# Edge products by 64-row half: packed first matmuls, per-tile weight layouts, and a rotated order of vector components

A Trainium2 kernel in raw Bass, reviewed for correctness before it was run.

## The reference

~~~python
import numpy as np
import jax
import jax.numpy as jnp
def _softmax(x, axis=-1):
    return jax.nn.softmax(x, axis=axis)
def _gelu(x):
    return jax.nn.gelu(x, approximate=True)
def _silu(x):
    return jax.nn.silu(x)
def _sigmoid(x):
    return jax.nn.sigmoid(x)
def _layernorm(x, axis=-1, eps=1e-05):
    m = jnp.mean(x, axis=axis, keepdims=True)
    v = jnp.var(x, axis=axis, keepdims=True)
    return (x - m) / jnp.sqrt(v + eps)
def _scatter_add(tgt, idx, src, axis=0):
    return tgt.at[idx].add(src)
def _segment_sum(src, seg, n):
    return jax.ops.segment_sum(src, seg, n)
kernel_name = 'mk_gnn_resnorm_d1_gnn_r32_7b1ed2'
def setup_inputs(seed: int=0):
    np.random.seed(seed)
    _w = jnp.asarray
    def _rec_inputs():
        import jax
        import jax.numpy as jnp
        _gk = jax.random.key(seed)
        x = -0.0005121 + 1.001 * jax.random.normal(jax.random.fold_in(_gk, 1), (50000, 160), jnp.float32)
        src = jax.random.randint(jax.random.fold_in(_gk, 2), (50000,), 0, 50000, jnp.int32)
        dst = jax.random.randint(jax.random.fold_in(_gk, 3), (50000,), 0, 50000, jnp.int32)
        _o = jnp.argsort(dst, stable=True)
        src = src[_o]
        dst = dst[_o]
        edge_attr_16 = -0.000191324 + 0.999809 * jax.random.normal(jax.random.fold_in(_gk, 12), (50000, 16), jnp.float32)
        edge_attr_4 = 0.000126197 + 0.999763 * jax.random.normal(jax.random.fold_in(_gk, 13), (50000, 4), jnp.float32)
        node_vec1 = jax.random.uniform(jax.random.fold_in(_gk, 14), (50000, 1), jnp.float32, 0.0, 1)
        return (x, src, dst, edge_attr_16, edge_attr_4, node_vec1)
    x, src, dst, edge_attr_16, edge_attr_4, node_vec1 = _rec_inputs()
    def _L0_gnn_setup():
        import jax, jax.numpy as jnp
        import numpy as np
        N = 625
        E = 10000
        MUL0 = 64
        MUL1 = 32
        FC_IN = 16
        FC_H = 64
        WNUM = 192
        key = jax.random.key(seed)
        ks = jax.random.split(key, 16)
        return {'x': jax.random.normal(ks[0], (N, MUL0 + 3 * MUL1), jnp.float32), 'node_attr': jnp.ones((N, 1), jnp.float32), 'edge_scalars': jax.random.normal(ks[1], (E, FC_IN), jnp.float32), 'edge_attr_sh': jax.random.normal(ks[2], (E, 4), jnp.float32), 'edge_src': jax.random.randint(ks[3], (E,), 0, N), 'edge_dst': jax.random.randint(ks[4], (E,), 0, N), 'Wfc1': jax.random.normal(ks[5], (FC_IN, FC_H), jnp.float32), 'Wfc2': jax.random.normal(ks[6], (FC_H, WNUM), jnp.float32), 'Wsc0': jax.random.normal(ks[7], (MUL0, MUL0), jnp.float32), 'Wsc1': jax.random.normal(ks[8], (MUL1, MUL1), jnp.float32), 'Wl1_0': jax.random.normal(ks[9], (MUL0, MUL0), jnp.float32), 'Wl1_1': jax.random.normal(ks[10], (MUL1, MUL1), jnp.float32), 'Wl2_s': jax.random.normal(ks[11], (MUL0 + MUL1, MUL0), jnp.float32), 'Wl2_v': jax.random.normal(ks[12], (MUL0 + MUL1, MUL1), jnp.float32), 'Wa': 0.1 * jax.random.normal(ks[13], (MUL0 + MUL1, 1), jnp.float32)}
    _L0_gnn_all = _L0_gnn_setup()
    _L0_gnn_in = {k: v for k, v in _L0_gnn_all.items() if k in ('Wfc1', 'Wfc2', 'Wsc0', 'Wsc1', 'Wl1_0', 'Wl1_1', 'Wl2_s', 'Wl2_v', 'Wa')}
    del _L0_gnn_all
    return {'x': x, 'src': src, 'dst': dst, 'edge_attr_16': edge_attr_16, 'edge_attr_4': edge_attr_4, 'node_vec1': node_vec1, 'L0_gnn_Wfc1': _L0_gnn_in['Wfc1'], 'L0_gnn_Wfc2': _L0_gnn_in['Wfc2'], 'L0_gnn_Wsc0': _L0_gnn_in['Wsc0'], 'L0_gnn_Wsc1': _L0_gnn_in['Wsc1'], 'L0_gnn_Wl1_0': _L0_gnn_in['Wl1_0'], 'L0_gnn_Wl1_1': _L0_gnn_in['Wl1_1'], 'L0_gnn_Wl2_s': _L0_gnn_in['Wl2_s'], 'L0_gnn_Wl2_v': _L0_gnn_in['Wl2_v'], 'L0_gnn_Wa': _L0_gnn_in['Wa']}
def reference(x, src, dst, edge_attr_16, edge_attr_4, node_vec1, L0_gnn_Wfc1, L0_gnn_Wfc2, L0_gnn_Wsc0, L0_gnn_Wsc1, L0_gnn_Wl1_0, L0_gnn_Wl1_1, L0_gnn_Wl2_s, L0_gnn_Wl2_v, L0_gnn_Wa):
    import jax
    import jax.numpy as jnp
    def _L0_gnn_ref(x, node_attr, edge_scalars, edge_attr_sh, edge_src, edge_dst, Wfc1, Wfc2, Wsc0, Wsc1, Wl1_0, Wl1_1, Wl2_s, Wl2_v, Wa):
        import jax, jax.numpy as jnp
        import numpy as np
        N = 625
        E = 10000
        MUL0 = 64
        MUL1 = 32
        FC_IN = 16
        FC_H = 64
        WNUM = 192
        n = x.shape[0]
        x0 = x[:, :MUL0]
        x1 = x[:, MUL0:].reshape(n, MUL1, 3)
        a = node_attr
        h = jax.nn.silu(edge_scalars @ (Wfc1 / jnp.sqrt(jnp.float32(FC_IN))))
        w = h @ (Wfc2 / jnp.sqrt(jnp.float32(FC_H)))
        w0 = w[:, :64]
        w1 = w[:, 64:128]
        w2 = w[:, 128:160]
        w3 = w[:, 160:192]
        inv8 = 1.0 / jnp.sqrt(jnp.float32(MUL0))
        inv32 = 1.0 / jnp.sqrt(jnp.float32(MUL1))
        sc = jnp.concatenate([x0 @ Wsc0 * a * inv8, (jnp.einsum('num,uv->nvm', x1, Wsc1) * a[..., None] * inv32).reshape(n, 3 * MUL1)], axis=1)
        f0 = x0 @ Wl1_0 * a * inv8
        f1 = jnp.einsum('num,uv->nvm', x1, Wl1_1) * a[..., None] * inv32
        e0 = f0[edge_src]
        e1 = f1[edge_src]
        sh0 = edge_attr_sh[:, :1]
        sh1 = edge_attr_sh[:, 1:4]
        mid0 = w0 * e0 * sh0
        mid1 = w3 * jnp.einsum('eum,em->eu', e1, sh1) / jnp.sqrt(3.0)
        mid2 = w1[:, :, None] * e0[:, :, None] * sh1[:, None, :]
        mid3 = w2[:, :, None] * e1 * sh0[:, :, None]
        cnt = jnp.clip(jax.ops.segment_sum(jnp.ones(edge_dst.shape, x.dtype), edge_dst, num_segments=n), 1.0)
        def smean(v):
            s = jax.ops.segment_sum(v, edge_dst, num_segments=n)
            return s / cnt.reshape((n,) + (1,) * (v.ndim - 1))
        n0, n1 = (smean(mid0), smean(mid1))
        n2, n3 = (smean(mid2), smean(mid3))
        scal = jnp.concatenate([n0, n1], axis=1)
        vec = jnp.concatenate([n2, n3], axis=1)
        inv96 = 1.0 / jnp.sqrt(jnp.float32(MUL0 + MUL1))
        alpha = scal @ Wa * a * inv96
        out_s = scal @ Wl2_s * a * inv96
        out_v = jnp.einsum('num,uv->nvm', vec, Wl2_v) * a[..., None] * inv96
        conv = jnp.concatenate([out_s, out_v.reshape(n, 3 * MUL1)], axis=1)
        return sc + alpha * conv
    x = _layernorm(x + _L0_gnn_ref(x, node_vec1, edge_attr_16, edge_attr_4, src, dst, L0_gnn_Wfc1, L0_gnn_Wfc2, L0_gnn_Wsc0, L0_gnn_Wsc1, L0_gnn_Wl1_0, L0_gnn_Wl1_1, L0_gnn_Wl2_s, L0_gnn_Wl2_v, L0_gnn_Wa), axis=-1)
    return x
_drawn_inputs = setup_inputs
def setup_inputs(seed=0):
    import zlib
    import numpy as np
    out = dict(_drawn_inputs(seed))
    spreads = {}
    factors = {'edge_attr_16': 8.0,
     'edge_attr_4': 8.0,
     'L0_gnn_Wfc1': 8.0,
     'L0_gnn_Wfc2': 8.0,
     'L0_gnn_Wl1_0': 8.0,
     'L0_gnn_Wl1_1': 8.0,
     'L0_gnn_Wl2_s': 8.0,
     'L0_gnn_Wl2_v': 8.0,
     'L0_gnn_Wa': 8.0}
    for name, (base, spread) in spreads.items():
        noise = np.random.default_rng([zlib.crc32(name.encode()), seed]).standard_normal(out[name].shape)
        drawn = base * np.exp(spread * noise) if base else spread * noise
        out[name] = jnp.asarray(drawn.astype(out[name].dtype))
    for name, factor in factors.items():
        out[name] = (out[name] * factor).astype(out[name].dtype)
    return out
~~~

## The kernel before

This version passed the check below.

Parts that the change does not touch are left out, as marked.

~~~python
from contextlib import ExitStack
from functools import partial
import concourse.bass as bass
from concourse import mybir
P = 128
F32 = mybir.dt.float32
I32 = mybir.dt.int32
ALU = mybir.AluOpType
ACT = mybir.ActivationFunctionType
AX_X = mybir.AxisListType.X
MUL0, MUL1 = 64, 32
VEC = 3 * MUL1
D = MUL0 + VEC
FC_IN, FC_H = 16, 64
HID = MUL0 + MUL1
BLOCK = 8
PAIRS = BLOCK // 2
QUAD = 4
GAT_RING = 4
SHA_RING = 6
AHEAD = 2
CONSTANTS = 14
TABLES = 18
STARTS = 44
FLAG = 56
WINDOWS = 34
GROUP = 4
CYCLE = GROUP * P
RING = 4
X_RING = 6
PART = 6
LAST_GROUPS = 4
EPS = 1e-5
XW = 1 + D
G_TURNED = MUL1
G_SPREAD = MUL1 + XW
G_Q = 0, G_SPREAD + MUL0 + 1
G_X1 = G_Q[0] + MUL1, G_Q[1] + MUL1
G_A = G_X1[0] + VEC, G_SPREAD + MUL0
G_X0 = G_A[0] + 1
GW = 2 * (G_X1[1] - G_X1[0])
GATE, CNT, LABEL = 0, 1 + D, 2 + D
SW = 2 + D
AW = 3 + D
RCNT, GRA = SW, SW + 1
LAB, RSTD = GRA + 1, GRA + 1 + 6
HALF = 64
WP = 60
WC_ROWS = 3
WINDOW = WC_ROWS * WP
Y_A = MUL1
Y_C = Y_A + 1 + D
YW = Y_C + 1 + MUL0
W_H = 0
W_W = W_H + 2 * P
W_E0 = W_W + 2 * P
W_E1 = W_E0 + P
W_YA = W_E1 + P
W_Y1 = W_YA + MUL1 + 1 + MUL0
W_SA = W_Y1 + VEC + 1 + MUL0
W_SB = W_SA + P
WC = W_SB + P
LAST = D - P
def gnn_kernel(nc, turned, spread, x_g, src_t, dst_t, dst_rows, sh_t, ea_t, weights, out):
    NP = turned.shape[0]
    T = src_t.shape[1]
    NB = T // BLOCK
    NQ = T // 2
    NS = T // QUAD
    NG = NP // (P * GROUP)
    NT = NP // P
    EP = T * P
    BASE = EP + WINDOW
    ROWS = NP + P
    EARLY = -(-RING * GROUP * WINDOW // (BLOCK * P))
    FILL = max(f for f in range(1, 9) if ROWS // P % f == 0)
    CH = 4
    assert NB - 1 >= WINDOWS + RING > EARLY + RING and WINDOWS > FLAG // 2 + 4 and NG // RING > 2 and NG % 2 == 0 and T <= 512 and NT < CH * P
    inv8, inv32 = MUL0 ** -0.5, MUL1 ** -0.5
    inv96 = HID ** -0.5
    inv_fc = FC_H ** -0.5
    rows = nc.dram_tensor("rows", [BASE + ROWS, AW], F32, kind="Internal").ap()
    starts_dram = nc.dram_tensor("starts_dram", [CH * P], F32, kind="Internal").ap()
    with ExitStack() as ctx:
        def sb(name, shape, dt=F32):
            return ctx.enter_context(nc.sbuf_tensor(name, shape, dt))
        def sem(name):
            return ctx.enter_context(nc.semaphore(name))
        ps = ctx.enter_context(nc.psum_tensor("ps", [P, 8, 512], F32))
        wt = sb("wt", [P, WC])
        wy = sb("wy", [P, WC - W_YA])
        ident = sb("ident", [P, P])
        later_mask = sb("later_mask", [P, P])
        columns = sb("columns", [P, 2, P])
        ones = sb("ones", [P, P])
        srcs = sb("srcs", [P, T], I32)
        dsts_i = sb("dsts_i", [P, T], I32)
        dsts = sb("dsts", [P, T])
        shs = sb("shs", [P, T, 4])
        eas = sb("eas", [P, NB, P])
        zeros = sb("zeros", [P, FILL, AW])
        pads = sb("pads", [WP, WC_ROWS, AW])
        heads_i = sb("heads_i", [1, T], I32)
        heads = sb("heads", [1, T])
        heads_all = sb("heads_all", [P, 2, T // 2])
        wrong_sum = sb("wrong_sum", [1, 1])
        bound = sb("bound", [P, CH])
        wrong = sb("wrong", [P, 1])
        tiles_below = sb("tiles_below", [P, CH])
        at_tile = sb("at_tile", [P, CH])
        at_tile_i = sb("at_tile_i", [P, CH], I32)
# ... lines 112 to 124 left out
        g_dst = sb("g_dst", [P, P], I32)
        g_node_i = sb("g_node_i", [P, 1], I32)
        g_node = sb("g_node", [P, 1])
        g_same = sb("g_same", [P, P])
        g_junk = sb("g_junk", [P, P])
        g_later = sb("g_later", [P, 1])
        g_spare = sb("g_spare", [P, 1])
        g_moved = sb("g_moved", [P, 1])
        g_row = sb("g_row", [P, 1], I32)
        g_sum = sb("g_sum", [P, AW])
        g_label = sb("g_label", [P, ROWS // P])
        gat = sb("gat", [P, GAT_RING * 2, GW])
        sha = sb("sha", [P, SHA_RING, QUAD, 4])
        qprod = sb("qprod", [P, QUAD, 3, MUL1])
        t_sb = sb("t_sb", [P, 2, 3, 2, P])
        h_sb = sb("h_sb", [P, 2, 2, P])
        e_sb = sb("e_sb", [P, 2, 4 * P])
        mid = sb("mid", [P, 2, 2, 2, 2, P])
        z = sb("z", [P, 2, 2, 1 + D])
        msg = sb("msg", [P, BLOCK, AW])
        xin = sb("xin", [P, X_RING, GROUP, XW])
        win = sb("win", [P, RING, 2, WC_ROWS, AW])
        xa = sb("xa", [P, 2, GROUP + 1, P])
        hot = sb("hot", [P, 2, 2, WC_ROWS, P])
        agg = sb("agg", [P, 2, GROUP, D])
# ... lines 150 to 160 left out
        shift = sb("shift", [P, RING, GROUP])
        def scratch(tile, first, dims, dt=F32):
            flat = tile[:].rearrange("p g k w -> p (g k w)")[:, first:first + dims[0] * dims[1]]
            return flat.bitcast(dt).rearrange("p (a b) -> p a b", b=dims[1])
# ... lines 165 to 298 left out
        def group_alive(i, b, behind):
            return not isinstance(i, int) or 0 <= RING * i + b - behind < NG
        def group_has(i, b, behind):
            return not isinstance(i, int) or RING * i + b - behind >= 0
        def groups(i, b, behind=0):
            return RING * i + (b - behind + 1)
        def side(h):
            return slice(h * HALF, h * HALF + WP)
        def block_rows(ap, first):
            return ap[bass.ds(first * P, P), :]
        @block.sync
        def _(sp):
            first = slice(0, 2 * BLOCK * 4), slice(0, 2 * P)
            rest = slice(2 * BLOCK * 4, T * 4)
            sh_all = shs[:].rearrange("p t m -> p (t m)")
            ea_all = eas[:].rearrange("p b e -> p (b e)")
            sp.dma_start(srcs[:, 0:2 * BLOCK], src_t[:, 0:2 * BLOCK]).then_inc(srcs_in, 16)
            sp.dma_start(sh_all[:, first[0]], sh_t[:, first[0]]).then_inc(tables_in, 16)
            sp.dma_start(wt[:, 0:W_YA], weights[:, 0:W_YA]).then_inc(weights_in, 16)
            sp.dma_start(ea_all[:, first[1]], ea_t[:, first[1]]).then_inc(weights_in, 16)
            sp.dma_start(srcs[:, 2 * BLOCK:T], src_t[:, 2 * BLOCK:T]).then_inc(more_srcs_in, 16)
            sp.dma_start(wt[:, W_YA:WC], weights[:, W_YA:WC]).then_inc(more_weights_in, 16)
            sp.dma_start(dsts_i[:], dst_t).then_inc(dsts_in, 16)
            with nc.allow_non_contiguous_dma("one number of each tile of edges, once"):
                sp.dma_start(heads_i[:].unsqueeze(2),
                             dst_rows[0:EP].rearrange("(o t p) -> o t p", o=1, p=P)[:, :, 0:1]
                             ).then_inc(order_in, 16)
# ... lines 326 to 328 left out
            def load_features(n):
                part = slice((2 + PART * n) * P, min(2 + PART * (n + 1), NB) * P)
                sp.dma_start(ea_all[:, part], ea_t[:, part]).then_inc(features_in[n], 16)
            sp.wait_ge(gathered[QUAD - 1], 16)
            sp.dma_start(sh_all[:, rest], sh_t[:, rest]).then_inc(sh_rest_in, 16)
            load_features(0)
            def store_messages(i):
                for half in range(2):
                    sp.wait_ge(msg_ready[1], PAIRS * i + (2 * half + 2))
                    sp.dma_start(
                        rows[bass.ds(i * (BLOCK * P) + half * (4 * P), 4 * P), :].rearrange(
                            "(p n) w -> p (n w)", n=4),
                        msg[:, 4 * half:4 * half + 4, :].rearrange("p n w -> p (n w)")
                    ).then_inc(messages_out[half], 16)
            def load_nodes(g):
                n = g % X_RING
# ... lines 345 to 360 left out
            for i in range(NB - 1):
# ... lines 362 to 364 left out
                if i == STARTS // 2 - 1:
# ... lines 366 to 369 left out
                    with nc.allow_non_contiguous_dma("one number of each tile of nodes, once"):
                        sp.dma_start(starts_dram.rearrange("(c p o) -> p c o", p=P, o=1),
                                     starts[:].unsqueeze(2)).then_inc(starts_out, 16)
                if i == STARTS // 2 + 1:
                    sp.wait_ge(starts_out, 16)
# ... lines 375 to 378 left out
                if 0 <= i - WINDOWS < RING:
                    if i == WINDOWS:
                        sp.wait_ge(prepared, 1)
                        for half in range(2):
                            sp.wait_ge(messages_out[half], 16 * EARLY)
                    general_now = sp.value_load(general_i[0:1, 0:1], min_val=0, max_val=1)
                    with sp.If(general_now == 0):
# ... lines 386 to 388 left out
            with sp.If(is_general != 0):
                store_messages(NB - 1)
                for half in range(2):
                    sp.wait_ge(messages_out[half], 16 * NB)
                sp.wait_ge(pads_out, 16)
                sp.wait_ge(zeros_set, 2)
                own = rows[BASE:BASE + ROWS, :].rearrange("(p r) w -> p r w", p=P)
                sp.dma_start(own.rearrange("p (r c) w -> p r (c w)", c=FILL),
                             zeros[:].rearrange("p c w -> p (c w)").unsqueeze(1).broadcast_to(
                                 [P, ROWS // P // FILL, FILL * AW])).then_inc(g_zeroed, 16)
                sp.wait_ge(g_zeroed, 16)
                with nc.allow_non_contiguous_dma("labels, in the general path"):
# ... lines 401 to 403 left out
                def load_tile(t):
                    sp.dma_start(g_msg[:], rows[bass.ds(t * P, P), :]).then_inc(g_loaded, 16)
                    sp.dma_start(g_dst[:], dst_rows[bass.ds(t * P, P)].partition_broadcast(P)
                                 ).then_inc(g_loaded, 16)
# ... lines 408 to 417 left out
            with sp.Else():
                store_messages(NB - 1)
                for half in range(2):
                    sp.wait_ge(messages_out[half], 16 * NB)
                sp.wait_ge(pads_out, 16)
            def step(i, b):
# ... lines 424 to 443 left out
        def _(pool):
            nc.gpsimd.memset(ident[:], 0.0).then_inc(consts_set, 1)
            nc.gpsimd.memset(msg[:, :, CNT], 1.0).then_inc(consts_ready, 1)
            nc.gpsimd.memset(ones[:], 1.0).then_inc(consts_ready, 1)
            nc.gpsimd.memset(eps[:], EPS).then_inc(consts_ready, 1)
# ... lines 449 to 453 left out
            def more_constants():
                for ap, pattern, base, mult in (
# ... lines 456 to 460 left out
                    nc.gpsimd.iota(ap.bitcast(I32), pattern=pattern, base=base,
                                   channel_multiplier=mult).then_inc(iotas_set, 1)
                pool.wait_ge(iotas_set, 5)
                nc.gpsimd.iota(columns[HALF:P].rearrange("p k e -> p (k e)").bitcast(I32),
# ... lines 465 to 502 left out
            with pool.If(pool.value_load(general_i[0:1, 0:1], min_val=0, max_val=1) != 0):
                with pool.Fori(0, T) as t:
# ... lines 505 to 507 left out
                    pool.indirect_dma_start(
                        out=rows, out_offset=bass.IndirectOffsetOnAxis(ap=g_row[:, 0:1], axis=0),
                        in_=g_sum[:], in_offset=None, compute_op=ALU.add).then_inc(g_added, 16)
            def step(i, b):
                b0, b3 = b % 2, (b - 3) % 2
# ... lines 513 to 535 left out
                if 0 <= old < NG - LAST_GROUPS:
# ... lines 537 to 540 left out
                    nc.gpsimd.tensor_scalar(fin[:, past, k, :], res[:, past, k, :],
                                            rstd[:, past, k:k + 1], shift[:, past, k:k + 1],
                                            ALU.mult, ALU.add).then_inc(fourth_ready, 1)
            node_steps(pool, step)
        @block.tensor
        def _(pe):
# ... lines 547 to 559 left out
            def turn(q, k):
# ... lines 561 to 563 left out
                for t in range(2):
                    last = nc.tensor.transpose(t_ps[:, k, 1 + t, :],
                                               gat[:, slot, G_Q[t]:G_Q[t] + P], ident[:])
                last.then_inc(t_ready, 1)
            def weigh(q):
                b = q % 2
                pe.wait_ge(t_out, 2 * q + 2)
                for t in range(2):
                    if q >= 2:
                        pe.wait_ge(msg_ready[t], 2 * (q - 2) + 1)
                    if q >= 1:
                        pe.wait_ge(e_out[t], q)
                    nc.tensor.matmul(e_ps[:, t, 2 * P:4 * P], wt[:, W_E1:W_E1 + P],
                                     t_sb[:, b, 1 + t].rearrange("p k e -> p (k e)"),
                                     start=True, stop=True)
                for t in range(2):
                    half = slice(t * MUL0, (t + 1) * MUL0)
                    last = nc.tensor.matmul(e_ps[:, t, 0:2 * P], wt[half, W_E0:W_E0 + P],
                                            t_sb[half, b, 0].rearrange("p k e -> p (k e)"),
                                            start=True, stop=True)
                last.then_inc(e_ready, 1)
                pe.wait_ge(h_out, 2 * q + 2)
                if q >= 1:
                    for t in range(2):
                        pe.wait_ge(mid_ready[t], q)
                for c in range(2):
                    w = W_W + c * P
                    for t in range(2):
                        half = slice(t * FC_H, (t + 1) * FC_H)
                        last = nc.tensor.matmul(w_ps[:, t, 2 * c * P:2 * (c + 1) * P],
                                                wt[half, w:w + P],
                                                h_sb[half, b].rearrange("p k e -> p (k e)"),
                                                start=True, stop=True)
                last.then_inc(w_ready, 1)
            def combine(q, k):
                p, y = 2 * q + k, y_ps[k]
                if p == 1:
                    pe.wait_ge(heads_out, 2)
                for t in range(2):
                    if p == 0:
                        pe.wait_ge(wy_ready, 8)
                    pe.wait_ge(mid_ready[t], q + 1)
                    if k == 0:
                        pe.wait_ge(e_out[t], min(q + 2, NS))
                    if q >= 1:
                        pe.wait_ge(msg_ready[t], p - 1)
                    nc.tensor.matmul(y[:, t, 0:W_Y1 - W_YA], mid[:, q % 2, t, 0, k, :],
                                     wy[:, 0:W_Y1 - W_YA], start=True, stop=True)
                    nc.tensor.matmul(y[:, t, W_Y1 - W_YA:YW], mid[:, q % 2, t, 1, k, :],
                                     wy[:, W_Y1 - W_YA:W_SA - W_YA],
                                     start=True, stop=True).then_inc(y_ready[t], 1)
            def step(d):
                if alive(d, 0):
                    first_layer(d)
                for k in range(2):
                    if alive(d, 0):
                        turn(d, k)
                    if alive(d, 3):
                        combine(d - 3, k)
                if alive(d, 1):
                    weigh(d - 1)
            def spread_heads():
                pe.wait_ge(heads_ready, 1)
                for n in range(2):
                    last = nc.tensor.matmul(heads_ps[:, n, :], ones[0:1, :],
                                            heads[:, n * (T // 2):(n + 1) * (T // 2)],
                                            start=True, stop=True)
                last.then_inc(heads_spread, 1)
                pe.wait_ge(wrong_ready, 1)
                nc.tensor.matmul(wrong_ps, wrong[:], ones[:, 0:1], start=True,
                                 stop=True).then_inc(wrong_summed, 1)
            edge_steps(step, {1: spread_heads})
            pe.wait_ge(prepared, 1)
            with pe.If(pe.value_load(general_i[0:1, 0:1], min_val=0, max_val=1) != 0):
                with pe.Fori(0, T) as t:
                    pe.wait_ge(g_same_ready, t + 1)
                    nc.tensor.matmul(g_ps, g_same[:], g_msg[:, 0:SW], start=True,
                                     stop=True).then_inc(g_summed, 1)
            def step(i, b):
                if group_alive(i, b, 0):
# ... lines 644 to 646 left out
                    for k in range(GROUP + 1):
                        last = nc.tensor.transpose(xt_ps[:, k, :], xa[:, b % 2, k, :], ident[:])
                    last.then_inc(xt_ready, 1)
                if group_alive(i, b, 1):
                    b1 = (b - 1) % 2
# ... lines 652 to 657 left out
                    for k in range(2):
                        for c in range(WC_ROWS):
                            for h in range(2):
                                last = nc.tensor.matmul(
                                    agg_ps[b1][:, 2 * h + k, 0:SW], hot[side(h), b1, k, c, :],
                                    win[side(h), (b - 1) % RING, k, c, 0:SW],
                                    start=c == 0, stop=c == WC_ROWS - 1)
                    last.then_inc(agg_done, 1)
                    pe.wait_ge(xt_out, groups(i, b, 1))
                    if group_has(i, b, 2):
# ... lines 668 to 671 left out
                    last = nc.tensor.matmul(scb_ps.rearrange("p k w -> p (k w)"),
                                            xt[:, b1, GROUP, :],
                                            wy[:, W_SB - W_YA:WC - W_YA], start=True, stop=True)
                    last.then_inc(sc_ready, 1)
            pe.wait_ge(h_out, 2 * NS)
            pe.wait_ge(t_out, 2 * NS)
            node_steps(pe, step)
        @block.scalar
        def _(act):
            act.wait_ge(consts_ready, 4)
            nc.scalar.activation(std[:, 0, 0:1], eps[:], ACT.Silu).then_inc(table_ready, 1)
            def take_turned(q, k):
# ... lines 684 to 688 left out
                nc.scalar.activation(h_sb[:, b, k, :], h_ps[:, k], ACT.Silu,
                                     scale=FC_IN ** -0.5).then_inc(h_out, 1)
                nc.scalar.activation(t_sb[:, b, :, k, :], t_ps[:, k], ACT.Copy).then_inc(t_out, 1)
            def take_second(q, k):
                p = 2 * q + k
                for t in range(2):
                    act.wait_ge(y_ready[t], p + 1)
                    if p >= 2:
                        act.wait_ge(msg_ready[t], p - 1)
# ... lines 698 to 714 left out
            def take_std(g):
# ... lines 716 to 721 left out
                nc.scalar.activation(std[:, past], stats[:, past, :, 2], ACT.Sqrt,
                                     scale=1.0 / D, bias=eps[:, 0:1]).then_inc(std_ready, 1)
            def normalise(g, tiles):
                past = g % RING
                act.wait_ge(shift_ready, g + 1)
                if g >= RING:
                    act.wait_ge(stored[past // 2], 16 * (g // RING))
                for k in range(tiles):
                    last = nc.scalar.activation(fin[:, past, k, :], res[:, past, k, :],
                                                ACT.Identity, bias=shift[:, past, k:k + 1],
                                                scale=rstd[:, past, k:k + 1])
                last.then_inc(fin_ready, 1)
            def step(i, b):
                b0, old = b % 2, RING * i + b - 5
# ... lines 736 to 743 left out
                if group_alive(i, b, 2):
# ... lines 745 to 747 left out
                    for k in range(GROUP):
                        last = nc.scalar.activation(agg[:, b0, k, :], agg_ps[b0][:, k, 1:1 + D],
                                                    ACT.Copy, scale=coef[:, b0, k:k + 1])
                    last.then_inc(agg_ready, 1)
                if group_alive(i, b, 2) and group_alive(i, b, 2 - X_RING):
                    g = RING * i + b - 2
                    act.wait_ge(pre_ready, g + 1)
                    act.wait_ge(ra_ready, g + 1)
                    act.dma_start(xin[:, g % X_RING].rearrange("p k w -> p (k w)"),
                                  block_rows(x_g, g + X_RING)).then_inc(x_in[g % X_RING], 16)
                if b % 2 == 1 and 1 <= old <= NG - LAST_GROUPS:
                    act.wait_ge(fin_ready, old)
# ... lines 760 to 776 left out
        def _(dve):
# ... lines 778 to 781 left out
            def prepare(q):
                ring = q % SHA_RING
                if q == 2 * BLOCK // QUAD:
                    dve.wait_ge(sh_rest_in, 16)
                for n in range(QUAD):
                    dve.wait_ge(gathered[q % GAT_RING * QUAD + n], 16 * (q // GAT_RING + 1))
                if q >= SHA_RING:
                    dve.wait_ge(msg_ready[1], 2 * (q - SHA_RING) + 2)
                step = G_A[1] - G_A[0]
                a = gat[:, slots(q), G_A[0]:G_A[0] + 2 * step].rearrange(
                    "p k (t w) -> p k t w", t=2)[:, :, :, 0:1]
                nc.vector.tensor_tensor(
                    sha[:, ring].rearrange("p (k t) m -> p k t m", t=2),
                    shs[:, QUAD * q:QUAD * (q + 1), :].rearrange("p (k t) m -> p k t m", t=2),
                    a.broadcast_to([P, 2, 2, 4]), ALU.mult).then_inc(sha_ready, 1)
                tiles = gat[:, slots(q), :].rearrange("p k (t w) -> p (k t) w", t=2)
                if q >= 1:
                    dve.wait_ge(q_ready, q)
                dve.wait_ge(sha_ready, q + 1)
                nc.vector.tensor_tensor(
                    qprod[:],
                    tiles[:, :, G_X1[0]:G_X1[0] + VEC].rearrange("p t (m u) -> p t m u", m=3),
                    sha[:, ring, :, 1:4].unsqueeze(3).broadcast_to([P, QUAD, 3, MUL1]),
                    ALU.mult).then_inc(qprod_ready, 1)
                dve.wait_ge(qprod_ready, q + 1)
                nc.vector.tensor_reduce(tiles[:, :, G_Q[0]:G_Q[0] + MUL1],
                                        qprod[:].rearrange("p t m u -> p t u m"), AX_X,
                                        ALU.add).then_inc(q_ready, 1)
            def multiply(q, t):
                dve.wait_ge(w_ready, q + 1)
                dve.wait_ge(e_out[t], q + 1)
                if q >= 2:
                    dve.wait_ge(y_ready[t], 2 * (q - 2) + 2)
                nc.vector.tensor_tensor(
                    mid[:, q % 2, t].rearrange("p c k e -> p (c k e)"), w_ps[:, t], e_sb[:, t],
                    ALU.mult).then_inc(mid_ready[t], 1)
            def label(q):
                half = slice(q % 2 * QUAD, (q % 2 + 1) * QUAD)
                if q >= 2:
                    dve.wait_ge(messages_out[q % 2], 16 * (q // 2))
                nc.vector.tensor_copy(msg[:, half, LABEL], dsts[:, QUAD * q:QUAD * (q + 1)]
                                      ).then_inc(label_ready, 1)
            def finish(q, k):
                p, ring, y = 2 * q + k, q % SHA_RING, y_ps[k]
                for t in range(2):
                    n = 2 * k + t
                    dve.wait_ge(zc_ready[t], p + 1)
                    if p >= 2:
                        dve.wait_ge(msg_ready[t], p - 1)
                    nc.vector.tensor_tensor(
                        z[:, k, t, 1 + MUL0:].rearrange("p (m v) -> p m v", m=3),
                        y[:, t, 0:MUL1].unsqueeze(1).broadcast_to([P, 3, MUL1]),
                        sha[:, ring, n, 1:4].unsqueeze(2).broadcast_to([P, 3, MUL1]),
                        ALU.mult).then_inc(zb_ready[t], 1)
                    dve.wait_ge(zb_ready[t], p + 1)
                    nc.vector.scalar_tensor_tensor(
                        out=msg[:, q % 2 * QUAD + n, 0:1 + D], in0=y[:, t, Y_A:Y_C],
                        scalar=sha[:, ring, n, 0:1], in1=z[:, k, t, :],
                        op0=ALU.mult, op1=ALU.add).then_inc(msg_ready[t], 1)
            def step(d):
                if alive(d, 2):
                    multiply(d - 2, 0)
                if alive(d, 3):
                    label(d - 3)
                    finish(d - 3, 0)
                if alive(d, 2):
                    multiply(d - 2, 1)
                if alive(d, 3):
                    finish(d - 3, 1)
# ... lines 851 to 986 left out
                if d == FLAG + 2:
                    find_spans()
                if d == FLAG + 3:
                    find_shortest()
                if d == FLAG + 4:
                    find_flag()
                if d == FLAG + 5:
                    move_starts()
                if d == FLAG + 6:
                    choose_starts()
            prepare(0)
            dve.wait_ge(more_weights_in, 16)
            nc.vector.tensor_scalar(wy[:, 0:W_Y1 - W_YA], wt[:, W_YA:W_Y1], inv_fc * inv8 * inv96,
                                    None, ALU.mult).then_inc(wy_ready, 1)
            nc.vector.tensor_scalar(wy[0:MUL1, W_Y1 - W_YA:W_SA - W_YA], wt[0:MUL1, W_Y1:W_SA],
                                    inv_fc * inv32 * inv96 * 3 ** -0.5, None,
                                    ALU.mult).then_inc(wy_ready, 1)
            for m in range(3):
                part = slice((m + 1) * MUL1, (m + 2) * MUL1)
                nc.vector.tensor_scalar(wy[part, W_Y1 - W_YA:W_SA - W_YA], wt[part, W_Y1:W_SA],
                                        inv_fc * inv32 * inv96, None,
                                        ALU.mult).then_inc(wy_ready, 1)
            nc.vector.tensor_scalar(wy[0:MUL0, W_SA - W_YA:W_SB - W_YA], wt[0:MUL0, W_SA:W_SB],
                                    inv8, None, ALU.mult).then_inc(wy_ready, 1)
            nc.vector.tensor_scalar(wy[MUL0:P, W_SA - W_YA:W_SB - W_YA], wt[MUL0:P, W_SA:W_SB],
                                    inv32, None, ALU.mult).then_inc(wy_ready, 1)
            nc.vector.tensor_scalar(wy[:, W_SB - W_YA:WC - W_YA], wt[:, W_SB:WC], inv32,
                                    None, ALU.mult).then_inc(wy_ready, 1)
            dve.wait_ge(dsts_in, 16)
            nc.vector.tensor_scalar(dsts_i[:], dsts_i[:], CYCLE - 1, None, ALU.bitwise_and
                                    ).then_inc(dsts_low_ready, 1)
            dve.wait_ge(dsts_low_ready, 1)
            nc.vector.tensor_copy(dsts[:], dsts_i[:]).then_inc(dsts_ready, 1)
            dve.wait_ge(dsts_ready, 1)
# ... lines 1021 to 1055 left out
            def finish_last():
# ... lines 1057 to 1061 left out
                def take_shift(g):
# ... lines 1063 to 1071 left out
                    ).then_inc(shift_ready, 1)
                def normalise(g, first):
                    past = g % RING
                    dve.wait_ge(shift_ready, g + 1)
                    dve.wait_ge(stored[past // 2], 16 * (g // RING))
                    for k in range(first, GROUP):
                        last = nc.vector.tensor_scalar(
                            fin[:, past, k, :], res[:, past, k, :], rstd[:, past, k:k + 1],
                            shift[:, past, k:k + 1], ALU.mult, ALU.add)
                    last.then_inc(last_fin_ready, 1)
                whole_stats(NG - 2)
                take_shift(NG - 3)
# ... lines 1084 to 1088 left out
            def step(i, b):
# ... lines 1090 to 1100 left out
                if adding:
                    dve.wait_ge(agg_done, g)
                    nc.vector.tensor_scalar(cnt[:, b0], agg_ps[b0][:, :, CNT], 1.0, None,
                                            ALU.max).then_inc(cnt_ready, 1)
                if moving:
                    dve.wait_ge(win_in[b], 16 * GROUP * (i + 1))
# ... lines 1107 to 1118 left out
                if adding:
                    dve.wait_ge(rcnt_ready, g)
                    nc.vector.tensor_tensor(ra[:, b0], agg_ps[b0][:, :, RCNT], xin[:, nodes, :, 0],
                                            ALU.mult).then_inc(ra_ready, 1)
                if scaling:
                    dve.wait_ge(std_ready, groups(i, b, 5))
# ... lines 1125 to 1130 left out
                if adding:
                    dve.wait_ge(ra_ready, g)
                    nc.vector.tensor_tensor(agg_ps[b0][:, :, GRA], agg_ps[b0][:, :, GATE],
                                            ra[:, b0], ALU.mult).then_inc(gra_ready, 1)
                    dve.wait_ge(sc_ready, g)
                    if group_has(i, b, 4):
                        dve.wait_ge(res_ready, groups(i, b, 4))
                    for sc, n, w in ((sca_ps, 0, P), (scb_ps, P, LAST)):
                        last = nc.vector.tensor_tensor(
                            pre[:, b0, :, n:n + w], sc, xin[:, nodes, :, 1 + n:1 + n + w],
                            ALU.add)
                    last.then_inc(pre_ready, 1)
                if scaling:
                    dve.wait_ge(rstd_ps_ready, groups(i, b, 5))
# ... lines 1145 to 1149 left out
                if adding:
                    dve.wait_ge(gra_ready, g)
                    nc.vector.tensor_tensor(coef[:, b0], agg_ps[b0][:, :, GRA], ra[:, b0],
                                            ALU.mult).then_inc(coef_ready, 1)
                if measuring:
                    dve.wait_ge(res_ready, groups(i, b, 4))
# ... lines 1156 to 1160 left out
            node_steps(dve, step)
def pack_weights(np, Wfc1, Wfc2, Wsc0, Wsc1, Wl1_0, Wl1_1, Wl2_s, Wl2_v, Wa):
    w = np.zeros((P, WC), np.float32)
    for k in range(2):
        for q in range(2):
            for s in range(2):
                row = ((k * 2 + q) * 2 + s) * FC_IN
                col = W_H + q * P + s * FC_H
                w[row:row + FC_IN, col:col + FC_H] = Wfc1
    for s in range(2):
        half = slice(s * MUL0, (s + 1) * MUL0)
        rows = slice(s * FC_H, (s + 1) * FC_H)
        w[rows, W_W:W_W + P] = Wfc2[:, 0:P]
        col = W_W + P
        w[rows, col:col + MUL1] = Wfc2[:, P + MUL1:]
        for m in range(3):
            w[rows, col + (m + 1) * MUL1:col + (m + 2) * MUL1] = Wfc2[:, P:P + MUL1]
        for c in range(2):
            w[half, W_E0 + c * MUL0:W_E0 + (c + 1) * MUL0] = Wl1_0
    w[MUL0:P, W_YA:W_YA + MUL1] = Wl2_v[:MUL0]
    w[0:MUL0, W_YA + MUL1] = Wa[:MUL0, 0]
    w[0:MUL0, W_YA + MUL1 + 1:W_Y1] = Wl2_s[:MUL0]
    for m in range(3):
        part = slice((m + 1) * MUL1, (m + 2) * MUL1)
        w[part, W_E1 + part.start:W_E1 + part.stop] = Wl1_1
        w[part, W_Y1 + m * MUL1:W_Y1 + (m + 1) * MUL1] = Wl2_v[MUL0:]
    w[0:MUL1, W_E1:W_E1 + MUL1] = Wl1_1
    w[0:MUL1, W_Y1 + VEC] = Wa[MUL0:, 0]
    w[0:MUL1, W_Y1 + VEC + 1:W_SA] = Wl2_s[MUL0:]
    w[0:MUL0, W_SA:W_SA + MUL0] = Wsc0
    for n in range(2):
        part = slice(MUL0 + n * MUL1, MUL0 + (n + 1) * MUL1)
        w[part, W_SA + part.start:W_SA + part.stop] = Wsc1
    for n in range(4):
        part = slice(n * MUL1, (n + 1) * MUL1)
        w[part, W_SB + part.start:W_SB + part.stop] = Wsc1
    return w
def by_component(v):
    return v.reshape(-1, MUL1, 3).transpose(0, 2, 1).reshape(-1, VEC)
def unpack(out):
    out = out.reshape(-1, P, 2 * GROUP, D).transpose(0, 2, 1, 3).reshape(-1, D).copy()
    out[:, MUL0:] = out[:, MUL0:].reshape(-1, 3, MUL1).transpose(0, 2, 1).reshape(-1, VEC)
    return out
def kernel(x, src, dst, edge_attr_16, edge_attr_4, node_vec1, **weights):
    import numpy as np
    import concourse.bacc as bacc
    from concourse.bass_utils import run_bass_kernel_spmd
    x, src, dst, ea, sh, a = (np.asarray(v) for v in
                              (x, src, dst, edge_attr_16, edge_attr_4, node_vec1))
    named = {k.removeprefix("L0_gnn_"): np.asarray(v) for k, v in weights.items()}
    N, E = x.shape[0], src.shape[0]
    NP = (N // (2 * GROUP * P) + 1) * 2 * GROUP * P
    T = -(-E // (BLOCK * P)) * BLOCK
    EP = T * P
    def rows(v, n, fill=0):
        return np.concatenate([v, np.full((n - v.shape[0],) + v.shape[1:], fill, v.dtype)])
    def tiles(v):
        v = v.reshape(T // 4, P, 4, -1).transpose(1, 0, 2, 3)
        return np.ascontiguousarray(v).reshape(P, -1)
    def by_group(v, n):
        return np.ascontiguousarray(v.reshape(-1, n, P, v.shape[1]).transpose(0, 2, 1, 3)
                                    ).reshape(v.shape[0] // n, -1)
    dst_p = rows(dst, EP, NP - 1)
    x0, x1 = x[:, :MUL0], by_component(x[:, MUL0:])
    gap = np.zeros((N, MUL1), x.dtype)
    arrays = {
        "turned": rows(np.concatenate([x1, a, x0], 1), NP),
        "spread": rows(np.concatenate([x0, a, gap, x1], 1), NP),
        "x_g": by_group(rows(np.concatenate([a, x0, x1], 1), NP), GROUP),
        "src_t": tiles(rows(src, EP)),
        "dst_t": tiles(dst_p),
        "dst_rows": rows(dst, EP + P, NP - 1),
        "sh_t": tiles(rows(sh, EP)),
        "ea_t": np.ascontiguousarray(
            rows(ea, EP).reshape(T // BLOCK, 2, P, 2, 2, FC_IN).transpose(3, 1, 4, 5, 0, 2)
        ).reshape(P, T // BLOCK * P),
        "weights": pack_weights(np, **named),
    }
    nc = bacc.Bacc("TRN2", target_bir_lowering=False, num_devices=1)
    args = [nc.dram_tensor(name, v.shape, mybir.dt.from_np(v.dtype), kind="ExternalInput").ap()
            for name, v in arrays.items()]
    out = nc.dram_tensor("out", (NP // (2 * GROUP), 2 * GROUP * D), F32, kind="ExternalOutput").ap()
    gnn_kernel(nc, *args, out)
    r = run_bass_kernel_spmd(nc, [arrays], core_ids=[0])
    return unpack(r.results[0]["out"])[:N]
~~~

## The change

The first edge matmuls multiply by block-diagonal or duplicated weights, so the change splits them into eight 64×64 products that occupy the four quarters of the PE array and spread over two PSUM banks. The second tile of each pair uses the mirrored row layout, so `W_W` and `wy` get one version per tile, and the two output matmuls become equal at 129 columns each. Vector components come out in the order 1, 2, 0. The edge attributes carry a fifth column for this, `x_g` is packed in that order, and `unpack` restores the original one.

~~~diff
--- before.py
+++ after.py
@@ -16,8 +16,9 @@
 BLOCK = 8
 PAIRS = BLOCK // 2
 QUAD = 4
 GAT_RING = 4
+SH = 5
 SHA_RING = 6
 AHEAD = 2
 CONSTANTS = 14
 TABLES = 18
@@ -47,18 +48,18 @@
 HALF = 64
 WP = 60
 WC_ROWS = 3
 WINDOW = WC_ROWS * WP
-Y_A = MUL1
-Y_C = Y_A + 1 + D
-YW = Y_C + 1 + MUL0
+YH = 1 + MUL0 + 2 * MUL1
+Y_B = 1 + D
+Y_C = Y_B + MUL1
+YW = 2 * YH
 W_H = 0
 W_W = W_H + 2 * P
 W_E0 = W_W + 2 * P
 W_E1 = W_E0 + P
 W_YA = W_E1 + P
-W_Y1 = W_YA + MUL1 + 1 + MUL0
-W_SA = W_Y1 + VEC + 1 + MUL0
+W_SA = W_YA + 4 * YH
 W_SB = W_SA + P
 WC = W_SB + P
 LAST = D - P
 def gnn_kernel(nc, turned, spread, x_g, src_t, dst_t, dst_rows, sh_t, ea_t, weights, out):
@@ -72,9 +73,9 @@
     EP = T * P
     BASE = EP + WINDOW
     ROWS = NP + P
     EARLY = -(-RING * GROUP * WINDOW // (BLOCK * P))
-    FILL = max(f for f in range(1, 9) if ROWS // P % f == 0)
+    FILL = max(f for f in range(1, 5) if ROWS // P % f == 0)
     CH = 4
     assert NB - 1 >= WINDOWS + RING > EARLY + RING and WINDOWS > FLAG // 2 + 4 and NG // RING > 2 and NG % 2 == 0 and T <= 512 and NT < CH * P
     inv8, inv32 = MUL0 ** -0.5, MUL1 ** -0.5
     inv96 = HID ** -0.5
@@ -95,9 +96,9 @@
         ones = sb("ones", [P, P])
         srcs = sb("srcs", [P, T], I32)
         dsts_i = sb("dsts_i", [P, T], I32)
         dsts = sb("dsts", [P, T])
-        shs = sb("shs", [P, T, 4])
+        shs = sb("shs", [P, T, SH])
         eas = sb("eas", [P, NB, P])
         zeros = sb("zeros", [P, FILL, AW])
         pads = sb("pads", [WP, WC_ROWS, AW])
         heads_i = sb("heads_i", [1, T], I32)
@@ -133,9 +134,9 @@
         g_row = sb("g_row", [P, 1], I32)
         g_sum = sb("g_sum", [P, AW])
         g_label = sb("g_label", [P, ROWS // P])
         gat = sb("gat", [P, GAT_RING * 2, GW])
-        sha = sb("sha", [P, SHA_RING, QUAD, 4])
+        sha = sb("sha", [P, SHA_RING, QUAD, SH])
         qprod = sb("qprod", [P, QUAD, 3, MUL1])
         t_sb = sb("t_sb", [P, 2, 3, 2, P])
         h_sb = sb("h_sb", [P, 2, 2, P])
         e_sb = sb("e_sb", [P, 2, 4 * P])
@@ -307,10 +308,10 @@
         def block_rows(ap, first):
             return ap[bass.ds(first * P, P), :]
         @block.sync
         def _(sp):
-            first = slice(0, 2 * BLOCK * 4), slice(0, 2 * P)
-            rest = slice(2 * BLOCK * 4, T * 4)
+            first = slice(0, 2 * BLOCK * SH), slice(0, 2 * P)
+            rest = slice(2 * BLOCK * SH, T * SH)
             sh_all = shs[:].rearrange("p t m -> p (t m)")
             ea_all = eas[:].rearrange("p b e -> p (b e)")
             sp.dma_start(srcs[:, 0:2 * BLOCK], src_t[:, 0:2 * BLOCK]).then_inc(srcs_in, 16)
             sp.dma_start(sh_all[:, first[0]], sh_t[:, first[0]]).then_inc(tables_in, 16)
@@ -572,16 +573,20 @@
                     if q >= 2:
                         pe.wait_ge(msg_ready[t], 2 * (q - 2) + 1)
                     if q >= 1:
                         pe.wait_ge(e_out[t], q)
-                    nc.tensor.matmul(e_ps[:, t, 2 * P:4 * P], wt[:, W_E1:W_E1 + P],
-                                     t_sb[:, b, 1 + t].rearrange("p k e -> p (k e)"),
-                                     start=True, stop=True)
-                for t in range(2):
-                    half = slice(t * MUL0, (t + 1) * MUL0)
-                    last = nc.tensor.matmul(e_ps[:, t, 0:2 * P], wt[half, W_E0:W_E0 + P],
-                                            t_sb[half, b, 0].rearrange("p k e -> p (k e)"),
+                def first(t, of, half, made, c):
+                    rows_, cols = (slice(n * HALF, (n + 1) * HALF) for n in (half, made))
+                    w = W_E1 + rows_.start if of else W_E0
+                    return nc.tensor.matmul(e_ps[cols, t, 2 * c * P:2 * (c + 1) * P],
+                                            wt[rows_, w:w + HALF],
+                                            t_sb[rows_, b, (1 + t) * of].rearrange("p k e -> p (k e)"),
                                             start=True, stop=True)
+                for t, of, half, made, c in ((0, 0, 0, 0, 0), (0, 1, 1, 1, 0),
+                                             (1, 1, 0, 1, 1), (1, 1, 1, 0, 0),
+                                             (0, 1, 0, 0, 1), (0, 0, 0, 1, 1),
+                                             (1, 0, 1, 1, 0), (1, 0, 1, 0, 1)):
+                    last = first(t, of, half, made, c)
                 last.then_inc(e_ready, 1)
                 pe.wait_ge(h_out, 2 * q + 2)
                 if q >= 1:
                     for t in range(2):
@@ -600,19 +605,20 @@
                 if p == 1:
                     pe.wait_ge(heads_out, 2)
                 for t in range(2):
                     if p == 0:
-                        pe.wait_ge(wy_ready, 8)
+                        pe.wait_ge(wy_ready, 15)
                     pe.wait_ge(mid_ready[t], q + 1)
                     if k == 0:
                         pe.wait_ge(e_out[t], min(q + 2, NS))
                     if q >= 1:
                         pe.wait_ge(msg_ready[t], p - 1)
-                    nc.tensor.matmul(y[:, t, 0:W_Y1 - W_YA], mid[:, q % 2, t, 0, k, :],
-                                     wy[:, 0:W_Y1 - W_YA], start=True, stop=True)
-                    nc.tensor.matmul(y[:, t, W_Y1 - W_YA:YW], mid[:, q % 2, t, 1, k, :],
-                                     wy[:, W_Y1 - W_YA:W_SA - W_YA],
-                                     start=True, stop=True).then_inc(y_ready[t], 1)
+                    for c in range(2):
+                        last = nc.tensor.matmul(y[:, t, c * YH:(c + 1) * YH],
+                                                mid[:, q % 2, t, c, k, :],
+                                                wy[:, (2 * t + c) * YH:(2 * t + c + 1) * YH],
+                                                start=True, stop=True)
+                    last.then_inc(y_ready[t], 1)
             def step(d):
                 if alive(d, 0):
                     first_layer(d)
                 for k in range(2):
@@ -792,9 +798,9 @@
                     "p k (t w) -> p k t w", t=2)[:, :, :, 0:1]
                 nc.vector.tensor_tensor(
                     sha[:, ring].rearrange("p (k t) m -> p k t m", t=2),
                     shs[:, QUAD * q:QUAD * (q + 1), :].rearrange("p (k t) m -> p k t m", t=2),
-                    a.broadcast_to([P, 2, 2, 4]), ALU.mult).then_inc(sha_ready, 1)
+                    a.broadcast_to([P, 2, 2, SH]), ALU.mult).then_inc(sha_ready, 1)
                 tiles = gat[:, slots(q), :].rearrange("p k (t w) -> p (k t) w", t=2)
                 if q >= 1:
                     dve.wait_ge(q_ready, q)
                 dve.wait_ge(sha_ready, q + 1)
@@ -829,14 +835,14 @@
                     if p >= 2:
                         dve.wait_ge(msg_ready[t], p - 1)
                     nc.vector.tensor_tensor(
                         z[:, k, t, 1 + MUL0:].rearrange("p (m v) -> p m v", m=3),
-                        y[:, t, 0:MUL1].unsqueeze(1).broadcast_to([P, 3, MUL1]),
-                        sha[:, ring, n, 1:4].unsqueeze(2).broadcast_to([P, 3, MUL1]),
+                        y[:, t, Y_B:Y_C].unsqueeze(1).broadcast_to([P, 3, MUL1]),
+                        sha[:, ring, n, 2:5].unsqueeze(2).broadcast_to([P, 3, MUL1]),
                         ALU.mult).then_inc(zb_ready[t], 1)
                     dve.wait_ge(zb_ready[t], p + 1)
                     nc.vector.scalar_tensor_tensor(
-                        out=msg[:, q % 2 * QUAD + n, 0:1 + D], in0=y[:, t, Y_A:Y_C],
+                        out=msg[:, q % 2 * QUAD + n, 0:1 + D], in0=y[:, t, 0:Y_B],
                         scalar=sha[:, ring, n, 0:1], in1=z[:, k, t, :],
                         op0=ALU.mult, op1=ALU.add).then_inc(msg_ready[t], 1)
             def step(d):
                 if alive(d, 2):
@@ -995,18 +1001,20 @@
                 if d == FLAG + 6:
                     choose_starts()
             prepare(0)
             dve.wait_ge(more_weights_in, 16)
-            nc.vector.tensor_scalar(wy[:, 0:W_Y1 - W_YA], wt[:, W_YA:W_Y1], inv_fc * inv8 * inv96,
-                                    None, ALU.mult).then_inc(wy_ready, 1)
-            nc.vector.tensor_scalar(wy[0:MUL1, W_Y1 - W_YA:W_SA - W_YA], wt[0:MUL1, W_Y1:W_SA],
-                                    inv_fc * inv32 * inv96 * 3 ** -0.5, None,
-                                    ALU.mult).then_inc(wy_ready, 1)
-            for m in range(3):
-                part = slice((m + 1) * MUL1, (m + 2) * MUL1)
-                nc.vector.tensor_scalar(wy[part, W_Y1 - W_YA:W_SA - W_YA], wt[part, W_Y1:W_SA],
-                                        inv_fc * inv32 * inv96, None,
-                                        ALU.mult).then_inc(wy_ready, 1)
+            for t in range(2):
+                for c in range(2):
+                    for half in range(2):
+                        cols = slice((2 * t + c) * YH, (2 * t + c + 1) * YH)
+                        parts = [(half * HALF, HALF, inv8)]
+                        if (half + t) % 2 != c:
+                            parts = [(half * HALF, MUL1, inv32 if c == 0 else inv32 * 3 ** -0.5),
+                                     (half * HALF + MUL1, MUL1, inv32)]
+                        for row, n, scale in parts:
+                            nc.vector.tensor_scalar(
+                                wy[row:row + n, cols], wt[row:row + n, W_YA + cols.start:W_YA + cols.stop],
+                                inv_fc * scale * inv96, None, ALU.mult).then_inc(wy_ready, 1)
             nc.vector.tensor_scalar(wy[0:MUL0, W_SA - W_YA:W_SB - W_YA], wt[0:MUL0, W_SA:W_SB],
                                     inv8, None, ALU.mult).then_inc(wy_ready, 1)
             nc.vector.tensor_scalar(wy[MUL0:P, W_SA - W_YA:W_SB - W_YA], wt[MUL0:P, W_SA:W_SB],
                                     inv32, None, ALU.mult).then_inc(wy_ready, 1)
@@ -1169,38 +1177,45 @@
                 w[row:row + FC_IN, col:col + FC_H] = Wfc1
     for s in range(2):
         half = slice(s * MUL0, (s + 1) * MUL0)
         rows = slice(s * FC_H, (s + 1) * FC_H)
-        w[rows, W_W:W_W + P] = Wfc2[:, 0:P]
-        col = W_W + P
-        w[rows, col:col + MUL1] = Wfc2[:, P + MUL1:]
-        for m in range(3):
-            w[rows, col + (m + 1) * MUL1:col + (m + 2) * MUL1] = Wfc2[:, P:P + MUL1]
-        for c in range(2):
-            w[half, W_E0 + c * MUL0:W_E0 + (c + 1) * MUL0] = Wl1_0
-    w[MUL0:P, W_YA:W_YA + MUL1] = Wl2_v[:MUL0]
-    w[0:MUL0, W_YA + MUL1] = Wa[:MUL0, 0]
-    w[0:MUL0, W_YA + MUL1 + 1:W_Y1] = Wl2_s[:MUL0]
-    for m in range(3):
-        part = slice((m + 1) * MUL1, (m + 2) * MUL1)
-        w[part, W_E1 + part.start:W_E1 + part.stop] = Wl1_1
-        w[part, W_Y1 + m * MUL1:W_Y1 + (m + 1) * MUL1] = Wl2_v[MUL0:]
-    w[0:MUL1, W_E1:W_E1 + MUL1] = Wl1_1
-    w[0:MUL1, W_Y1 + VEC] = Wa[MUL0:, 0]
-    w[0:MUL1, W_Y1 + VEC + 1:W_SA] = Wl2_s[MUL0:]
+        w0, w1, w2, w3 = (Wfc2[:, n:m] for n, m in
+                          ((0, HALF), (HALF, P), (P, P + MUL1), (P + MUL1, HID + HID)))
+        made = [w0, w2, w2, w3, w2, w1], [w2, w2, w0, w1, w3, w2]
+        w[rows, W_W:W_W + 2 * P] = np.concatenate(made[s], 1)
+        w[half, W_E0:W_E0 + MUL0] = Wl1_0
+        for n in range(2):
+            part = slice(s * HALF + n * MUL1, s * HALF + (n + 1) * MUL1)
+            w[part, W_E1 + part.start:W_E1 + part.stop] = Wl1_1
+    for t in range(2):
+        here, there = t * HALF, (1 - t) * HALF
+        col = W_YA + 2 * t * YH
+        w[here:here + MUL0, col] = Wa[:MUL0, 0]
+        w[here:here + MUL0, col + 1:col + 1 + MUL0] = Wl2_s[:MUL0]
+        for n in range(2):
+            row, c = there + n * MUL1, col + 1 + MUL0 + n * MUL1
+            w[row:row + MUL1, c:c + MUL1] = Wl2_v[MUL0:]
+        col += YH
+        w[here:here + MUL1, col + 2 * MUL1] = Wa[MUL0:, 0]
+        w[here:here + MUL1, col + 2 * MUL1 + 1:col + YH] = Wl2_s[MUL0:]
+        w[here + MUL1:here + MUL0, col:col + MUL1] = Wl2_v[MUL0:]
+        w[there:there + MUL0, col + MUL1:col + 2 * MUL1] = Wl2_v[:MUL0]
     w[0:MUL0, W_SA:W_SA + MUL0] = Wsc0
     for n in range(2):
         part = slice(MUL0 + n * MUL1, MUL0 + (n + 1) * MUL1)
         w[part, W_SA + part.start:W_SA + part.stop] = Wsc1
     for n in range(4):
         part = slice(n * MUL1, (n + 1) * MUL1)
         w[part, W_SB + part.start:W_SB + part.stop] = Wsc1
     return w
-def by_component(v):
-    return v.reshape(-1, MUL1, 3).transpose(0, 2, 1).reshape(-1, VEC)
+ORDER = [1, 2, 0]
+def by_component(v, order=(0, 1, 2)):
+    return v.reshape(-1, MUL1, 3).transpose(0, 2, 1)[:, list(order)].reshape(-1, VEC)
 def unpack(out):
     out = out.reshape(-1, P, 2 * GROUP, D).transpose(0, 2, 1, 3).reshape(-1, D).copy()
-    out[:, MUL0:] = out[:, MUL0:].reshape(-1, 3, MUL1).transpose(0, 2, 1).reshape(-1, VEC)
+    vec = out[:, MUL0:].reshape(-1, 3, MUL1).copy()
+    for n, m in enumerate(ORDER):
+        out[:, MUL0 + m::3] = vec[:, n]
     return out
 def kernel(x, src, dst, edge_attr_16, edge_attr_4, node_vec1, **weights):
     import numpy as np
     import concourse.bacc as bacc
@@ -1225,13 +1240,13 @@
     gap = np.zeros((N, MUL1), x.dtype)
     arrays = {
         "turned": rows(np.concatenate([x1, a, x0], 1), NP),
         "spread": rows(np.concatenate([x0, a, gap, x1], 1), NP),
-        "x_g": by_group(rows(np.concatenate([a, x0, x1], 1), NP), GROUP),
+        "x_g": by_group(rows(np.concatenate([a, x0, by_component(x[:, MUL0:], ORDER)], 1), NP), GROUP),
         "src_t": tiles(rows(src, EP)),
         "dst_t": tiles(dst_p),
         "dst_rows": rows(dst, EP + P, NP - 1),
-        "sh_t": tiles(rows(sh, EP)),
+        "sh_t": tiles(rows(np.concatenate([sh, sh[:, 1:2]], 1), EP)),
         "ea_t": np.ascontiguousarray(
             rows(ea, EP).reshape(T // BLOCK, 2, P, 2, 2, FC_IN).transpose(3, 1, 4, 5, 0, 2)
         ).reshape(P, T // BLOCK * P),
         "weights": pack_weights(np, **named),
~~~

## The check

The check is the build for the chip, then a run in the instruction-level simulator with its race detector on. The run must end, and the outputs must be finite and agree with the reference within bounds. The ways it can end:

A. it passes
B. a data race: two accesses to the same memory (SBUF, PSUM or DRAM) that nothing orders, a PSUM bank conflict among them
C. a semaphore race: a wait that different increments can meet, or an increment or clear that is not ordered with a wait and can change what the wait sees
D. deadlock or hang: instructions wait on each other for ever, whether the build finds the cycle, the simulator stops, or the run times out
E. NaN or inf turns up in an output or on the way
F. wrong values: finite, but they differ from the reference by more than the check allows
G. a read of memory that was never written or still holds another tile's data, or an access out of bounds
H. the build refuses the kernel: no space, an operand or instruction that the hardware rules do not allow, or a check of the builder such as low-precision accumulation
I. the chip stops the program with an error

## The review, before the run

**Layout of e against w.** `t_sb[.., 1+t]` holds q, x1_0, x1_1, x1_2 in four bands of 32 rows. `t_sb[.., 0]` holds x0 of tile t in half t.
- Tile 0, c=0: rows 0–63 are e0 and rows 64–127 are x1_1, x1_2. This meets `[w0, w2, w2]`.
- Tile 0, c=1: q, x1_0, then e0. This meets `[w3, w2, w1]`.
- Tile 1, c=0: x1_1, x1_2, then e0, against `[w2, w2, w0]`.
- Tile 1, c=1: e0, q, x1_0, against `[w1, w3, w2]`.

The eight tuples write each (t, column half, c) exactly once, so `e_ps` has no unwritten part. `W_E1 + rows_.start` selects the matching diagonal 64×64 block.

**wy.** For tile 0, Wa[:64] and Wl2_s[:64] sit on the e0 rows of c=0, Wa[64:] and Wl2_s[64:] on the q rows, and Wl2_v[64:] sits on rows 64–95 and 96–127 and, in c=1, on rows 32–63. Wl2_v[:64] sits on the w1 rows, and tile 1 mirrors all of this. The scale test `(half + t) % 2 != c` gives inv8 on all e0 rows, inv32 on x1 rows, and inv32/√3 on the q rows only. The column sum is 65+64 = 129 and 32+32+65 = 129, so YW stays 258 and Y_C stays 193. The unshown ACT copy into `z` should therefore read the same columns as before.

**Counts.** Of the eight (t, c, half) cases, four give two writes and four give one, which makes 12. Three writes for the SA and SB parts bring this to 15, matching `pe.wait_ge(wy_ready, 15)`. `e_ready` and `y_ready` still rise once per call, from the last matmul.

**Component order.** `sha[.., 2:5]` is m = 1, 2, 0, the same order as y columns 65–160. q still uses `1:4` with the natural order in the gathered rows. `x_g` uses ORDER. Each component gets the same Wsc1, and the layer norm ignores order. `unpack` writes `vec[:, n]` to `64+m::3` from a copy.

**Edge attributes.** `shs`, `sha`, both DMA slices, the broadcast and `sh_t` all use five columns.

**PSUM order between engines.** `weigh` now waits for `msg_ready` and `e_out` of both tiles before any write. The values are unchanged. `finish(q-2, 0)` depends only on an earlier `combine`, so moving the wait forward closes no cycle. Any alias of `e_ps` with `y_ps` keeps its guards.

**Least trusted place: eight tiled matmuls in two banks.** Write A and B for the banks of t=0 and t=1. The (row tile, column tile, bank) order is:
1. 0,0,A
2. 64,64,A
3. 0,64,B
4. 64,0,B
5. 0,0,A
6. 0,64,A
7. 64,64,B
8. 64,0,B

The Trainium skill's PSUM page says that writes from different row tiles collide in one bank × quadrant. The first four use different array tiles, and those that share a bank use different quadrants. Matmul 6 meets matmul 2's bank and quadrants, but it needs the array tile of 3, which started after 2 and lasts as long. Matmul 7 meets 3's, but starts after 6, which waited for 3. No such pair overlaps. A checker that goes by whole bank would object. `start=True` clears written bits and leaves data, and nothing accumulates here, as in the old version.

**Build.** Output at partition 64 from rows at 0 is a legal tile position, though no visible earlier matmul in the kernel used column tiling. SBUF grows by 2064 bytes for `wt` and `wy`, 1568 for `shs` and 96 for `sha`. ROWS//P is 393 = 3·131, so FILL stays 3 and saves nothing. Counting the visible tensors and likely sizes for the rest gives about 195 KB of roughly 213 KB. No visible line still uses `Y_A` or `W_Y1`.

**Numerics.** fp32 throughout, and the dropped terms were zeros.

A 79%, B 7%, C 1%, D 2%, E 1%, F 4%, G 1%, H 4%, I 1%
Forecast: A

## The result

The version failed with a data race.

~~~text
PsumBankConflict: PSUM bank conflict (core 0): PE WRITE(ps) and the earlier PE WRITE(ps) both use PSUM bank 2, partitions 64-95, and nothing orders them: the earlier instruction is PE instruction #18 and engine PE is only synchronized with PE instructions through #8. PSUM collision: two Tensor Engine matmuls from different row tiles (stationary operands at SBUF partitions 64 and 0, tiling mode 64x64) write the same PSUM bank quadrant (partitions 64-127 and 64-127) without ordering. The PE array runs different row tiles of one tiling mode concurrently; on trn2 this is NRT error 1004 (PSUM_COLLISION) at 4 or more fp32 columns per matmul and silently wrong sums at 1-2 columns. Order the two with a semaphore wait, or put them on different banks. (neuron-cc's scheduler fences such pairs, in a pass concourse does not run; Tile serializes the accesses to each PSUM bank.)
Prior Instruction I-6258 :  PE Matmult out=[dt.float32@ps_set+263168:[[4096, 64], [1, 256]]] in=[dt.float32@t_sb_set+98560:[[1536, 64], [1, 256]], dt.float32@wt_set+99264:[[1540, 64], [1, 64]]] start_tensor_calc=True stop_tensor_calc=True tile_size=(64, 64) tile_position=(64, 64) 
Current Instruction I-6262 :  PE Matmult out=[dt.float32@ps_set+263424:[[4096, 64], [1, 256]]] in=[dt.float32@t_sb_set:[[1536, 64], [1, 256]], dt.float32@wt_set+512:[[1540, 64], [1, 64]]] start_tensor_calc=True stop_tensor_calc=True tile_size=(64, 64) tile_position=(0, 64) 
~~~

## Why

**The two instructions.** The message gives enough to place both in the list of eight that `weigh` walks.

The strides show 4096 fp32 per partition in `ps`, 1536 in `t_sb` and 1540 in `wt`.
- **Earlier write:** `ps_set+263168` is 64·4096 + 1024, so partition 64, bank 2, column 0. Its inputs are `t_sb_set+98560` = 64·1536 + 256 (row 64, second slot) and `wt_set+99264` = 64·1540 + 704, which is `W_E1` (640) + 64. That is `(0, 1, 1, 1, 0)`, the second tuple.
- **Later write:** `ps_set+263424` is 64·4096 + 1280, so the same partitions and bank at column 256. Its inputs are `t_sb_set` and `wt_set+512`, which is `W_E0`. That is `(0, 0, 0, 1, 1)`, the sixth tuple.

The instruction names I-6258 and I-6262 are four apart, as the second and sixth are. Both read the `b` = 0 half of `t_sb`, so `q` is even.

**The fault.** Both matmuls write `e_ps[64:128, 0, ...]`, one at columns 0–255 and the other at 256–511 of the same bank. The second takes its stationary operand from partition 64 (tile position 64,64) and the sixth from partition 0 (tile position 0,64). These are different row tiles of the 64×64 mode in one bank × quadrant.

No wait stands inside the loop over the eight tuples. The waits on `msg_ready` and `e_out` come before it, and `e_ready` rises only after the eighth. Hence the message: the earlier write is #18, while PE is synchronized with its own work only through #8. Disjoint columns do not help, because the rule goes by bank and quadrant.

By the same reading, the third tuple (row 0, bank of `t` = 1, partitions 64–127) and the seventh (row 64, same place) form a second unordered pair. The message does not reach it.

**Why the old form was clean.** Its tiled matmuls read `wt[half, W_E0:W_E0 + P]` and wrote bank `t` from row half `t`, so each bank had one row tile. The other matmul used all 128 rows, so it was not a different row tile of the same mode.

**Repair.** None is shown. Reordering the list alone cannot cure it. For `t` = 0, three products come from row half 0 and one from half 1. Two quadrant pairs of two products each must therefore mix row tiles once, and `t` = 1 mirrors this.

A small repair is one new semaphore: increment it on the third matmul's completion, and have PE wait for `q + 1` before the sixth. The wording "synchronized … through" suggests that this covers the second and third matmuls together, hence both pairs. It is a real ordering of these two pairs and does not merely silence the checker. Not run.

The other course the message names is a different bank for one of each pair, but then the copies that fill `e_sb`, which are not printed, would have to change to keep the layout that `multiply` reads. Not run.

The new `wy` scales, the fifth `sh` column, `ORDER` and `FILL` have nothing to do with this message. The evidence does not settle whether later parts would pass once the two pairs are ordered, whether the values are right, or what the wait costs.

## On a chip

It may: the Trainium skill's page on PSUM reports that different row tiles of one tiling mode writing one bank × quadrant raise error 1004 at four or more fp32 columns, and each matmul here writes 256. Nothing shown measures whether the second and sixth matmuls really overlap in time, with three others issued between them, so harm on every run is not established.

## The review in hindsight

The review went to the right place, listed all eight tile positions correctly and named both pairs, then dismissed them and forecast A with B at 7%.

The step that failed: "it needs the array tile of 3, which started after 2 and lasts as long. Matmul 7 meets 3's, but starts after 6, which waited for 3. No such pair overlaps." That is a timing estimate from array occupancy, and it assumes that one matmul holding an array tile orders another's PSUM writes in a different one. The question for this check was which line orders the two writes, and the loop `for t, of, half, made, c in (...)` has no wait or increment until `last.then_inc(e_ready, 1)`. The rule it cited from the PSUM page also leaves this synchronization to software, and the vendor's guide quoted there names the bank without the quadrant.

"A checker that goes by whole bank would object" holds as written, but this checker objected at bank × quadrant, the granularity the review itself had used.

## What to carry to other kernels

When one matmul is split into row and column tiles, write down (row tile, bank, quadrant) for each piece. Any two pieces of one tiling mode that share bank and quadrant but differ in row tile need a semaphore wait or an explicit drain between them, or different banks or quadrants, even if their columns are disjoint. Issue order on the tensor engine and estimates of how long an array tile stays busy do not order such a pair for the race check. Count first whether the placement of the pieces in banks and quadrants mixes row tiles, which no reordering of the same pieces changes; where it does, plan the wait or the bank from the start.
